# A change to a kernel

A Trainium2 kernel in raw Bass. Each change is traced through the code before it is run; then its result is given, and at the end why.

## The inputs

The reference program's inputs, by name, type and shape:

~~~text
x: float32 [8, 256, 128]
ctx_1024: float32 [8, 64, 128]
mask_SxS2_if1: int32 [256, 64]
mask_BxS2_bk0: bool [8, 64]
L0_xattn_w_sim: float32 [384]
L0_xattn_b_sim: float32 [1]
L0_xattn_W_qv: float32 [512, 128]
L0_xattn_b_qv: float32 [128]
L0_ffn_gate_w: float32 [128, 8]
L0_ffn_gate_b: float32 [8]
L0_ffn_w1: float32 [8, 128, 512]
L0_ffn_b1: float32 [8, 512]
L0_ffn_w2: float32 [8, 512, 128]
L0_ffn_b2: float32 [8, 128]
L1_xattn_Wq: float32 [128, 128]
L1_xattn_bq: float32 [128]
L1_xattn_Wk: float32 [128, 128]
L1_xattn_bk: float32 [128]
L1_xattn_Wv: float32 [128, 128]
L1_xattn_bv: float32 [128]
L1_xattn_Wo: float32 [128, 128]
L1_xattn_bo: float32 [128]
L1_ffn_bn_gamma: float32 [128]
L1_ffn_bn_beta: float32 [128]
L1_ffn_w_q: float32 [2048, 128]
L1_ffn_keys_p: float32 [8, 32, 2, 128]
L1_ffn_down: float32 [8192, 128]
L1_ffn_up: float32 [8192, 128]
L2_xattn_q_w: float32 [128, 128]
L2_xattn_q_b: float32 [128]
L2_xattn_kv_w: float32 [128, 256]
L2_xattn_kv_b: float32 [256]
L2_xattn_proj_w: float32 [128, 128]
L2_xattn_proj_b: float32 [128]
L2_ffn_router_w0: float32 [128, 32]
L2_ffn_wg0: float32 [32, 128, 64]
L2_ffn_wu0: float32 [32, 128, 64]
L2_ffn_wd0: float32 [32, 64, 128]
L2_ffn_router_w1: float32 [128, 32]
L2_ffn_wg1: float32 [32, 128, 64]
L2_ffn_wu1: float32 [32, 128, 64]
L2_ffn_wd1: float32 [32, 64, 128]
L3_xattn_Wq: float32 [128, 1024]
L3_xattn_bq: float32 [1024]
L3_xattn_Wk: float32 [128, 1024]
L3_xattn_bk: float32 [1024]
L3_xattn_Wv: float32 [128, 1024]
L3_xattn_bv: float32 [1024]
L3_xattn_Wo: float32 [1024, 128]
L3_xattn_bo: float32 [128]
L3_xattn_ln_gamma: float32 [128]
L3_xattn_ln_beta: float32 [128]
L3_ffn_gate_w: float32 [64, 128]
L3_ffn_gate_bias: float32 [64]
L3_ffn_We_gate: float32 [64, 128, 64]
L3_ffn_We_up: float32 [64, 128, 64]
L3_ffn_We_down: float32 [64, 64, 128]
L3_ffn_Ws_gate: float32 [128, 64]
L3_ffn_Ws_up: float32 [128, 64]
L3_ffn_Ws_down: float32 [64, 128]
~~~

## The kernel

This version passes the check below. Parts that the changes do not touch are left out, as marked.

~~~python
from contextlib import ExitStack
import concourse.bass as bass
from concourse import mybir
F32 = mybir.dt.float32
F32R = mybir.dt.float32r
BF16 = mybir.dt.bfloat16
I32 = mybir.dt.int32
U32 = mybir.dt.uint32
U8 = mybir.dt.uint8
ALU = mybir.AluOpType
ACT = mybir.ActivationFunctionType
AX = mybir.AxisListType
P = 128
D = 128
B, S, C = 8, 256, 64
T = B * S
NT = T // P
BLK = 512
NB = T // BLK
TPB = BLK // P
# ... lines 21 to 27 left out
PAIRS = 16
NH, NK = 8, 32
NE = NK * NK
# ... lines 31 to 33 left out
        self.eng, self.sem, self.n = eng, sem, 0
# ... lines 35 to 48 left out
def known(n, least):
    return not isinstance(n, int) or n >= least
# ... lines 51 to 76 left out
class Core:
    def __init__(self, nc, ctx, dram):
# ... lines 79 to 88 left out
        self.RB = sb("RB", [P, 16384])
# ... lines 90 to 97 left out
        self.iota = sb("iota", [P, E2])
        self.before = sb("before", [P, G3 * G3])
# ... lines 100 to 102 left out
        self.rows = sb("rows", [P, NROWS])
# ... lines 104 to 106 left out
        self.region = {"RA": self.RA, "RB": self.RB, "RC": self.RC, "XT": self.XT}
        self.PS = ctx.enter_context(nc.psum_tensor("PS", [P, 8, BLK], F32))
# ... lines 109 to 111 left out
    def sem(self, name):
        self.own_sems.append(self.nc.alloc_semaphore(name=name))
        return self.own_sems[-1]
# ... lines 115 to 123 left out
    def row(self, name):
        at, width = ROWS[name]
        return self.rows[:, at:at + width]
def over(ap, axis, n):
# ... lines 128 to 130 left out
    return ap.broadcast_to(shape)
# ... lines 132 to 145 left out
def norm_vector(dve, k, nm, own, loaded=None):
    st, mom = k.stats, k.mom
    mean2, dif, m2, difsq, var, mean, std, rstd = (mom[:, j, :] for j in range(8))
    if not nm.counted:
        for t in range(NT):
            if loaded and t % TPB == 0:
                dve.wait_ge(loaded[t // TPB], 16)
            own.mark(dve.bn_stats(st[:, t, :], nm.src[:, t, :]))
        own.wait()
    own.mark(dve.tensor_tensor(mean2, st[:, :, 1], st[:, :, 4], ALU.add))
    own.mark(dve.tensor_tensor(dif, st[:, :, 1], st[:, :, 4], ALU.subtract))
    own.settle(dve.tensor_tensor(m2, st[:, :, 2], st[:, :, 5], ALU.add))
    own.mark(dve.tensor_scalar(mean, mean2, 0.5, None, ALU.mult))
    own.settle(dve.scalar_tensor_tensor(difsq, dif, D / 4.0, dif, ALU.mult, ALU.mult))
# ... lines 160 to 162 left out
    for t in range(NT):
        dve.tensor_scalar(k.XN[:, t, :], nm.src[:, t, :], mean[:, t:t + 1], rstd[:, t:t + 1],
                          ALU.subtract, ALU.mult).then_inc(nm.xn_ready, 1)
def norm_scalar(act, k, nm, first=None):
# ... lines 167 to 169 left out
    if nm.turn:
        if first:
            first()
        for b in range(NB):
            act.wait_ge(nm.xt_turned, b + 1)
            act.activation(k.XT[:, bass.ts(b, BLK)], k.PS[:, b, :], ACT.Copy).then_inc(nm.xt_ready, 1)
# ... lines 176 to 185 left out
def setup(k):
# ... lines 187 to 194 left out
    k.ctxK = k.RB[0:C, 0:B * D].rearrange("p (b d) -> p b d", b=B)
    k.Wqv = k.RB[:, 1024:1536].rearrange("p (c n) -> p c n", c=4)
# ... lines 197 to 219 left out
def loads(sp, k):
# ... lines 221 to 223 left out
    sp.dma_start(k.rows[:], dram["rows"].broadcast_to([P, NROWS])).then_inc(k.small_loaded, 16)
# ... lines 225 to 235 left out
    sp.dma_start(k.RC[:, 6272:6400].bitcast(I32),
                 dram["mask2"].broadcast_to([P, B * C // 4])).then_inc(k.att_loaded, 16)
# ... lines 238 to 240 left out
    sp.dma_start(k.RC[:, 3584:4608], dram["up"]).then_inc(k.keys_loaded, 16)
# ... lines 242 to 247 left out
def additive_masks(dve, k):
    dve.wait_ge(k.att_loaded, 64)
    dve.tensor_scalar(k.mask1_add, k.mask1, 0, FAR, ALU.is_equal, ALU.mult).then_inc(k.masks_made, 1)
    dve.tensor_scalar(k.mask2_add, k.mask2, 0, FAR, ALU.not_equal, ALU.mult).then_inc(k.masks_made, 1)
def constants(pool, k, own):
    own.settle(pool.iota(k.iota[:], pattern=[[1, E2]], base=0, channel_multiplier=0,
# ... lines 254 to 264 left out
    own.settle(pool.memset(k.before[:], 1.0))
    own.settle(pool.affine_select(out=k.before[:], in_=k.before[:], compare_op=ALU.is_gt, fill=0.0, base=0,
# ... lines 267 to 274 left out
def similarity_attention(k):
    nc, PS, RB = k.nc, k.PS, k.RB
# ... lines 277 to 286 left out
    R = RB[:, 1536:2048]
    w2b = RB[:, 2048:2176]
    sim = RB[:, 2304:3328].rearrange("p (t c) -> p t c", t=NT)
    w14 = RB[:, 3328:4352].rearrange("p (b n) -> p b n", b=B)
    AT = RB[0:C, 4352:6400]
    HQ = RB[:, 6400:8448]
    F3 = RB[:, 8448:10496]
# ... lines 294 to 302 left out
    ones = k.RB[:, 2176:2304]
# ... lines 304 to 306 left out
    with nc.Block() as block:
# ... lines 308 to 319 left out
        def _(dve):
# ... lines 321 to 326 left out
            own.settle(dve.tensor_scalar(R, k.ctxT[:], k.col("w_sim", 2), k.col("w_sim", 0), ALU.mult, ALU.add))
            dve.tensor_scalar(w2b, ones, k.col("w_sim", 1), None, ALU.mult).then_inc(w_ready, 1)
# ... lines 329 to 339 left out
            dve.tensor_tensor(sim, sim, over(qrec, 2, C), ALU.mult).then_inc(a_ready, 1)
            dve.wait_ge(bexp, 1)
            own.settle(dve.reciprocal(brec, bsum))
            dve.tensor_scalar(batt, batt, brec, None, ALU.mult).then_inc(batt_ready, 1)
# ... lines 344 to 348 left out
            for b in range(B):
                ins = dve.scalar_tensor_tensor(w14[:, b, :], k.Wqv[:, 3, :], hc[:, b:b + 1], k.Wqv[:, 0, :],
                                               ALU.mult, ALU.add)
            ins.then_inc(w14_ready, 1)
            for q in range(NB):
                dve.wait_ge(hq_done, q + 1)
                dve.tensor_tensor(F3[:, bass.ts(q, BLK)], k.XT[:, bass.ts(q, BLK)], PS[:, q, :],
                                  ALU.mult).then_inc(f3_ready, 1)
# ... lines 357 to 369 left out
        def _(act):
# ... lines 371 to 376 left out
            for q in range(NB):
                act.activation(AT[:, bass.ts(q, BLK)], PS[0:C, q, :], ACT.Copy).then_inc(at_ready, 1)
            for q in range(NB):
                act.wait_ge(hq_done, q + 1)
                act.wait_ge(f3_ready, q + 1)
                act.activation(HQ[:, bass.ts(q, BLK)], PS[:, q, :], ACT.Copy).then_inc(hq_ready, 1)
# ... lines 383 to 385 left out
            pe.wait_ge(w_ready, 1)
            pe.wait_ge(nm.xt_ready, NB)
            for t in range(NT):
                b = t // 2
                pe.matmul(sim_ps[:, t, :], k.XT[:, bass.ts(t, P)], R[:, bass.ts(b, C)], start=True, stop=False)
                mm = pe.matmul(sim_ps[:, t, :], w2b, k.ctxT[:, bass.ts(b, C)], start=False, stop=True)
            mm.then_inc(sim_ready, 1)
            pe.wait_ge(max_ready, 1)
            for j in range(2):
                mm = pe.transpose(PS[0:B, MT, bass.ts(j, P)], q2[:, j, :], k.identf[:])
            mm.then_inc(mt_ready, 1)
            pe.wait_ge(a_ready, 1)
            for t in range(NT):
                mm = pe.transpose(PS[0:C, t // TPB, bass.ts(t % TPB, P)], sim[:, t, :], k.identf[:])
            mm.then_inc(at_turned, 1)
            pe.wait_ge(batt_ready, 1)
            for j in range(2):
                mm = pe.transpose(PS[:, BC, bass.ts(j, B)], batt[:, bass.ts(j, P)], k.identf[0:B, 0:B])
            mm.then_inc(bc_turned, 1)
            pe.wait_ge(bc_ready, 1)
            for b in range(B):
                for j in range(2):
                    mm = pe.matmul(PS[:, HC, b:b + 1], k.XN[:, 2 * b + j, :], bcol[:, j, b:b + 1],
                                   start=(j == 0), stop=(j == 1))
            mm.then_inc(hc_done, 1)
            pe.wait_ge(k.l0x_loaded, 32)
            for b in range(B):
                pe.wait_ge(at_ready, NB)
                mm = pe.matmul(PS[:, b // 2, bass.ts(b % 2, S)], k.ctxK[:, b, :], AT[:, bass.ts(b, S)],
                               start=True, stop=True)
                if b % 2:
                    mm.then_inc(hq_done, 1)
            pe.wait_ge(w14_ready, 1)
            pe.wait_ge(hq_ready, NB)
            for t in range(NT):
                o = PS[:, 4 + t // TPB, bass.ts(t % TPB, P)]
                pe.matmul(o, k.XT[:, bass.ts(t, P)], w14[:, t // 2, :], start=True, stop=False)
                pe.matmul(o, HQ[:, bass.ts(t, P)], k.Wqv[:, 1, :], start=False, stop=False)
                mm = pe.matmul(o, F3[:, bass.ts(t, P)], k.Wqv[:, 2, :], start=False, stop=True)
                if t % TPB == TPB - 1:
                    mm.then_inc(out_done, 1)
class Step:
    def __init__(self, gate, up, down, bias=0.0, spread=None, fresh=True):
        self.gate, self.up, self.down, self.bias = gate, up, down, bias
        self.spread, self.fresh = spread, fresh
        self.rows = gate.shape[1]
class Experts:
    GATE, UP, SPREAD, ACC, TURN = 0, 2, 4, 6, 7
    def __init__(self, k, name, passes, func):
        self.k, self.passes, self.func = k, passes, func
        self.gate_ready = k.sem(f"{name}_gate_ready")
        self.acted = k.sem(f"{name}_acted")
        self.up_ready = k.sem(f"{name}_up_ready")
# ... lines 439 to 444 stand in the diff
        self.out_added = k.sem(f"{name}_out_added")
        self.paced, self.paced_count = k.sem(f"{name}_paced"), k.sem(f"{name}_paced_count")
        self.K = len(passes[0])
        self.A = [k.RW[:, bass.ts(n, BLK)] for n in range(2)]
        self.M = [k.RW[:, bass.ts(2 + n, BLK)] for n in range(2)]
        self.OT = k.RW[:, bass.ts(4, BLK)]
        self.lag = 3
        self.even = self.K // 4 * 4
        self.HID = [k.RB[:, bass.ts(c % 4 if c < self.even else 4, BLK)] for c in range(self.K)]
        self.no, self.last, n = [], {}, -1
        for c, st in enumerate(passes[0]):
            n += st.spread is not None and st.fresh
            self.no.append(n)
            if st.spread is not None:
                self.last[n] = c
        self.KS = n + 1
    def bank_user(self, j, c):
        if c >= 2 or known(j, 1):
            odd = self.K % 2 and c == 0
            return j * self.K + (0 if odd else c - 1)
        return None
    def slot_user(self, j, c):
        if 4 <= c < self.even:
            return j * self.K + c - 3
        if known(j, 1):
            return j * self.K - self.K + (self.even - 3 + c if c < 4 else c + 1)
        return None
    def spread_user(self, j, n):
        if n >= 2:
            return j * self.K + self.last[n - 2] + 1
        if known(j, 1):
            return j * self.K - self.K + self.last[self.KS - 2 + n] + 1
        return None
    def blocks(self, eng, block):
        for g, steps in enumerate(self.passes):
            before = self.passes[max(g - 1, 0)]
            block(g * NB, 0, g, steps, before)
            with eng.Fori(1, NB) as i:
                block(i + g * NB, i, g, steps, steps)
def wait_user(eng, sem, count):
    if count is not None:
        eng.wait_ge(sem, count)
def experts_tensor(pe, e, r, extra=None):
    k, K, PS = e.k, e.K, e.k.PS
    def down(j, c, st):
        pe.wait_ge(e.weighted, j * K + c + 1)
        pe.matmul(PS[:, e.ACC, :], st.down, e.HID[c][0:st.rows, :], start=(c == 0 and extra is None),
                  stop=(c == K - 1)).then_inc(e.down_done, 1)
    def turn():
        for r in range(TPB):
            mm = pe.transpose(PS[:, e.TURN, bass.ts(r, P)], e.OT[:, bass.ts(r, P)], k.identf[:])
        mm.then_inc(e.out_turned, 1)
    def block(j, i, g, steps, before):
        x = k.XT[:, bass.ts(i, BLK)]
        for c, st in enumerate(steps):
            wait_user(pe, e.acted, e.bank_user(j, c))
            if st.rows < P:
                pe.sem_inc(e.paced, 1)
            pe.matmul(PS[0:st.rows, e.GATE + c % 2, :], st.gate, x, start=True,
                      stop=True).then_inc(e.gate_ready, 1)
            if st.up is not None:
                wait_user(pe, e.multiplied, e.bank_user(j, c))
                if st.rows < P:
                    pe.sem_inc(e.paced, 1)
                pe.matmul(PS[0:st.rows, e.UP + c % 2, :], st.up, x, start=True,
                          stop=True).then_inc(e.up_ready, 1)
            if isinstance(j, int) and j == 0 and c == 0:
                pe.wait_ge(r.wt_ready, r.stores)
# ... lines 513 to 519 stand in the diff
                          stop=True).then_inc(e.spread_ready, 1)
            if c >= e.lag:
                if c == e.lag and known(j, 1):
                    pe.wait_ge(e.acc_read, j)
                if c == e.lag and extra is not None:
                    pe.sem_inc(e.paced, 1)
                    extra(pe, i)
                down(j, c - e.lag, steps[c - e.lag])
            elif known(j, 1):
                down(j - 1, K - e.lag + c, before[K - e.lag + c])
            if c == e.lag + 1 and known(j, 1):
                turn()
    e.blocks(pe, block)
    last = len(e.passes) * NB - 1
    for c in range(K - e.lag, K):
        down(last, c, e.passes[-1][c])
    pe.wait_ge(e.acc_read, last + 1)
    turn()
def experts_scalar(act, e):
    PS, K = e.k.PS, e.K
    def copy_sum(blocks):
        act.wait_ge(e.down_done, blocks * K)
        act.activation(e.OT, PS[:, e.ACC, :], ACT.Copy).then_inc(e.acc_read, 1)
    def block(j, i, g, steps, before):
        for c, st in enumerate(steps):
            act.wait_ge(e.gate_ready, j * K + c + 1)
# ... lines 546 to 551 stand in the diff
    copy_sum(len(e.passes) * NB)
# ... lines 553 to 576 stand in the diff
        dve.tensor_tensor(x, x, PS[:, e.TURN, :], ALU.add).then_inc(e.out_added, 1)
    def count_block(blocks, i):
        if count:
            for r in range(TPB):
                count_tile(dve, k, k.X, i * TPB + r, e.out_added, blocks, e.paced_count)
    def block(j, i, g, steps, before):
        for c, st in enumerate(steps):
            m = j * K + c
            rows = slice(0, st.rows)
# ... lines 586 to 610 stand in the diff
        self.k, self.E, self.G, self.R, self.whole = k, experts, groups, NT * groups, whole
        n = NT * groups * experts
        RB = k.RB
        self.rows = lambda at: RB[:, at:at + n].rearrange("p (r e) -> p r e", e=experts)
        self.L, self.W, self.T1, self.T2 = (self.rows(at) for at in (0, 1024, 2048, 3072))
        self.parts = RB[:, 4096:4096 + n * PARTS // 2].bitcast(BF16).rearrange(
            "p (r a e) -> p r a e", a=PARTS, e=experts)
        self.top = RB[:, 5632:5632 + 8 * self.R].rearrange("p (r j) -> p r j", j=8)
        self.at = RB[:, 5888:5888 + 8 * self.R].bitcast(U32).rearrange("p (r j) -> p r j", j=8)
        self.z = RB[:, 6144:6144 + self.R]
        self.rz = RB[:, 6208:6208 + self.R]
        self.WT = RB[0:PARTS * experts, 6272:6272 + groups * T // 2].bitcast(BF16).rearrange(
            "p (g t) -> p g t", g=groups)
        self.WT32 = RB[0:experts, 8320:8320 + T]
        self.logits_ready = k.sem(f"{name}_logits_ready")
        self.shifted = k.sem(f"{name}_route_shifted")
        self.exped = k.sem(f"{name}_route_exped")
        self.parts_ready = k.sem(f"{name}_parts_ready")
        self.parts_turned = k.sem(f"{name}_parts_turned")
        self.wt_ready = k.sem(f"{name}_wt_ready")
        self.logits = k.PS[:, self.LOGITS:self.LOGITS + 2, :].rearrange("p a f -> p (a f)")[:, 0:n]
        self.stores = 2 * groups + (NB if whole else 0)
        self.parts_bank = 2 if whole else 4
def route_logits(pe, k, r, nm, gate, b):
    w = r.G * r.E
    pe.wait_ge(nm.xt_ready, b + 1)
    for t in range(TPB * b, TPB * (b + 1)):
        mm = pe.matmul(r.logits[:, bass.ts(t, w)], k.XT[:, bass.ts(t, P)], gate, start=True, stop=True)
    if b == NB - 1:
        mm.then_inc(r.logits_ready, 1)
def route_top2(dve, k, r, own, bias, renormalise):
    dve.wait_ge(r.logits_ready, 1)
    lg = r.logits.rearrange("p (r e) -> p r e", e=r.E)
    if bias is None:
        own.settle(dve.tensor_copy(r.L, lg))
    else:
        own.settle(dve.tensor_tensor(r.L, lg, over(bias, 1, r.R), ALU.add))
    for j in range(r.R):
        own.mark(dve.max(r.top[:, j, :], r.L[:, j, :]))
    own.wait()
    dve.tensor_tensor(r.W, r.L, r.top[:, :, 0:1].broadcast_to([P, r.R, r.E]), ALU.subtract).then_inc(r.shifted, 1)
    for j in range(r.R):
        own.mark(dve.max_index(r.at[:, j, :], r.top[:, j, :], r.L[:, j, :]))
    own.wait()
    iota = over(k.iota[:, 0:r.E], 1, r.R)
    own.mark(dve.tensor_tensor(r.T1, iota, r.at[:, :, 0:1].broadcast_to([P, r.R, r.E]), ALU.is_equal))
    own.settle(dve.tensor_tensor(r.T2, iota, r.at[:, :, 1:2].broadcast_to([P, r.R, r.E]), ALU.is_equal))
    own.settle(dve.tensor_tensor(r.T1, r.T1, r.T2, ALU.add))
    dve.wait_ge(r.exped, 1)
    if not renormalise:
        own.settle(dve.tensor_reduce(r.z, r.W, AX.X, ALU.add))
    own.settle(dve.tensor_tensor(r.W, r.W, r.T1, ALU.mult))
    if renormalise:
        own.settle(dve.tensor_reduce(r.z, r.W, AX.X, ALU.add))
    own.settle(dve.reciprocal(r.rz, r.z))
    if not renormalise:
        own.settle(dve.tensor_scalar(r.rz, r.rz, 0.5, None, ALU.mult))
    own.settle(dve.tensor_tensor(r.W, r.W, over(r.rz, 2, r.E), ALU.mult))
    route_parts(dve, r, own)
def route_parts(dve, r, own):
    for h in range(2):
        rows = slice(h * r.R // 2, (h + 1) * r.R // 2)
        w, left, parts = r.W[:, rows, :], r.T1[:, rows, :], r.parts[:, rows, :, :]
# ... lines 674 to 678 left out
def route_exp(act, r):
    act.wait_ge(r.shifted, 1)
    act.activation(r.W, r.W, ACT.Exp).then_inc(r.exped, 1)
def route_turn(pe, k, r):
# ... lines 683 to 690 left out
    if r.whole:
        for t in range(NT):
            mm = pe.transpose(k.PS[0:r.E, 4 + t // TPB, bass.ts(t % TPB, P)], r.W[:, t, :], k.identf[:])
        mm.then_inc(r.parts_turned, 1)
def route_store(act, k, r):
    n, m = PARTS * r.E, 0
    for h in range(2):
        for g in range(r.G):
            m += 1
            act.wait_ge(r.parts_turned, m)
            act.activation(r.WT[:, g, bass.ts(h, T // 2)], k.PB[0:n, r.parts_bank + 2 * g + h, :], ACT.Copy).then_inc(r.wt_ready, 1)
    if r.whole:
        act.wait_ge(r.parts_turned, m + 1)
        for q in range(NB):
            act.activation(r.WT32[:, bass.ts(q, BLK)], k.PS[0:r.E, 4 + q, :], ACT.Copy).then_inc(r.wt_ready, 1)
def gelu_experts(k):
# ... lines 707 to 710 left out
    steps = [Step(chunk(w1, c), None, chunk(w2, c),
                  bias=k.col("b1_0", c), spread=(k.one_sel[:, c // K0, :], 0), fresh=(c % K0 == 0))
             for c in range(E0 * K0)]
    ex = Experts(k, "l0f", [steps], ACT.Gelu)
    vec = k.sem("l0f_vector")
    def bias2(pe, i):
        pe.matmul(k.PS[:, ex.ACC, :], k.b2_0, r.WT32[:, bass.ts(i, BLK)], start=True, stop=False)
    with k.nc.Block() as block:
# ... lines 719 to 722 left out
        def _(dve):
# ... lines 724 to 726 left out
            experts_vector(dve, ex)
        @block.scalar
        def _(act):
            norm_scalar(act, k, nm)
            route_exp(act, r)
            act.preload_act_table(ex.func)
            route_store(act, k, r)
            experts_scalar(act, ex)
        @block.tensor
        def _(pe):
# ... lines 737 to 739 left out
            experts_tensor(pe, ex, r, extra=bias2)
# ... lines 741 to 749 left out
def heads_attention(k, hd, bias_row, weights_loaded, before=None, after=None):
    nc, PS = k.nc, k.PS
# ... lines 752 to 762 left out
    Kall = k.RB[:, 0:8192].rearrange("p (b h c) -> p b h c", b=B, h=H)
    Kflat = k.RB[:, 0:8192].rearrange("p (b n) -> p b n", b=B)
    VW = k.RB[:, 8192:16384].rearrange("p (b c n) -> p b c n", b=B, n=D)
    VWflat = k.RB[:, 8192:16384].rearrange("p (b n) -> p b n", b=B)
# ... lines 767 to 782 left out
    with nc.Block() as block:
        if before is not None:
            @block.sync
            def _(sp):
                before(sp)
        @block.vector
        def _(dve):
            own = Tally(dve, vec)
            dve.tensor_tensor(masked_bk.rearrange("p (n h) -> p n h", n=NC), over(hd.bk_all, 2, HPC),
                              over(hd.head_mask, 1, NC), ALU.mult).then_inc(bk_masked, 1)
# ... lines 793 to 797 left out
            for n, (c, heads) in enumerate(key_jobs):
                if n % 2 == 0:
                    dve.wait_ge(k_ready, n + 1)
                    for h in heads:
                        ins = dve.tensor_scalar(Kall[:, :, c * HPC + h, :], key_bank(n), hd.bk(c),
                                                hd.head_mask[:, h:h + 1], ALU.add, ALU.mult)
# ... lines 804 to 812 left out
            def step(n, r):
# ... lines 814 to 816 left out
                if known(n, 4):
# ... lines 818 to 822 left out
                if known(n, 1):
# ... lines 824 to 826 left out
                if known(n, 3):
                    add_out(n - 3)
                if known(n, 4):
# ... lines 830 to 845 left out
        def _(act):
# ... lines 847 to 852 left out
            def store_vw(b):
                act.wait_ge(vw_ready, b + 1)
                act.activation(VWflat[:, b, :], vw_ps[b % 2], ACT.Copy).then_inc(vw_stored, 1)
            norm_scalar(act, k, nm, first=store_values)
            act.wait_ge(bk_masked, 1)
            for n, (c, heads) in enumerate(key_jobs):
# ... lines 859 to 875 left out
            def step(n, r, ahead):
# ... lines 877 to 879 left out
                if known(n, 1):
                    act.wait_ge(out_ready, n)
                act.activation(PT, turn_ps, ACT.Copy).then_inc(p_stored, 1)
# ... lines 883 to 896 left out
        def _(pool):
            k.clear_last(pool)
            pool.wait_ge(v_biased, NC)
            def spread_values(b, r):
                if known(b, 2):
# ... lines 902 to 910 left out
                pool.tensor_tensor(o, v, m, ALU.mult).then_inc(v_spread, 1)
            rolled(pool, B, 2, spread_values)
            with pool.Fori(0, NT // 4) as i:
                for r in range(4):
                    pool.wait_ge(summed, i * 4 + r + 1)
                    sv = SS[r].rearrange("p (h c) -> p h c", c=C)
                    pool.tensor_tensor(sv, sv, over(rec[r], 2, C), ALU.mult).then_inc(normed, 1)
# ... lines 918 to 920 left out
        def _(pe):
# ... lines 922 to 937 left out
            for n, (c, heads) in enumerate(key_jobs):
# ... lines 939 to 942 left out
            def make_q(b, slot, j, ahead=False):
                if not ahead:
                    pe.wait_ge(q_stored, b * JOBS + j)
                elif j >= 2:
# ... lines 947 to 952 left out
            def scores(n, b, r):
# ... lines 954 to 956 left out
                if known(n, 2):
                    pe.wait_ge(shifted, n - 1)
                masked = hd.mask is not None
                if NC == 1:
                    for half in range(2):
                        mm = pe.matmul(to[:, bass.ts(half, BLK)], q(0), Kflat[:, b, bass.ts(half, BLK)],
                                       start=True, stop=not masked)
                        if masked:
                            m = hd.mask[:, r % 2, :] if hd.per_tile else hd.mask[:, b, :]
                            mm = pe.matmul(to[:, bass.ts(half, BLK)].rearrange("p (h c) -> p h c", c=C),
# ... lines 967 to 971 left out
            def turn(n, r):
                pe.wait_ge(normed, n + 1)
                if known(n, 1):
# ... lines 975 to 978 left out
            def output(n, b):
                pe.wait_ge(p_stored, n + 1)
                if known(n, 1):
# ... lines 982 to 986 left out
            def step(n, r, ahead):
# ... lines 988 to 994 left out
                if known(n, 1):
# ... lines 996 to 1025 left out
def narrow_attention(k, n, wa, mask, per_tile, before=None):
# ... lines 1027 to 1034 left out
    heads_attention(k, hd, f"bo{n}", [(k.att_loaded, 64), (k.masks_made, 2)], before)
def attention_1(k):
    narrow_attention(k, 1, k.Wa[0], k.mask1_add, True)
def product_keys(k):
    nc, PS, RA, RB, RC = k.nc, k.PS, k.RA, k.RB, k.RC
# ... lines 1040 to 1051 left out
    up = RC[:, 3584:4608].rearrange("p (n c) -> p n c", n=8)
    Wf = RC[:, 4608:5120]
    zT = RB[:, :].rearrange("p (n t) -> p n t", n=8)
    A = [RA[:, bass.ts(h, NE)] for h in range(NH)]
    Ssb = [k.RW[:, bass.ts(r, 512)] for r in range(2)]
    M = [k.RW[:, bass.ts(1 + r, 1024)] for r in range(2)]
# ... lines 1058 to 1065 left out
    def pair_scores(r, h):
        s0 = over(Ssb[r][:, bass.ts(h, NK)], 2, NK)
        s1 = over(Ssb[r][:, bass.ts(NH + h, NK)], 1, NK)
        return A[h].rearrange("p (a b) -> p a b", a=NK), s0, s1
    with nc.Block() as block:
        @block.vector
        def _(dve):
            own = Tally(dve, vec)
            norm_vector(dve, k, nm, own)
            for q in range(NB):
                dve.wait_ge(nm.xt_ready, q + 1)
                own.mark(dve.bn_stats(bn[:, bass.ts(q, 6)], k.XT[:, bass.ts(q, BLK)]))
# ... lines 1078 to 1081 left out
            own.settle(dve.tensor_tensor(scale[:, 0:1], brstd[:, 0:1], k.col("gamma"), ALU.mult))
            own.settle(dve.tensor_tensor(tmp[:, 0:1], scale[:, 0:1], mv[:, 0:1], ALU.mult))
# ... lines 1084 to 1096 left out
            def weigh(n, r, q):
                dve.wait_ge(g_turned, (n + 1) * NH)
                dve.wait_ge(z_stored, (q + 1) * 8)
                if known(n, 2):
                    dve.wait_ge(out_ready, n - 1)
                dve.tensor_tensor(M[r].rearrange("p (c t) -> p c t", c=8), gt.rearrange("p (c t) -> p c t", c=8),
                                  zT[:, :, bass.ts(n, P)], ALU.mult).then_inc(m_ready, 1)
# ... lines 1104 to 1106 left out
            def step(n, t, q):
                r = t % 2
                picks(n, r)
                if known(n, 2):
                    add_out(n - 2)
                if known(n, 1):
                    weigh(n - 1, 1 - r, q if t else q - 1)
                for h in range(NH):
                    dve.wait_ge(sig_ready, n * NH + h + 1)
                    dve.scalar_tensor_tensor(A[h], A[h], v8[:, h, 7:8], SG[h % 2], ALU.is_ge,
                                             ALU.mult).then_inc(g_ready, 1)
# ... lines 1118 to 1126 left out
            weigh(NT - 1, 1, NB - 1)
            add_out(NT - 1)
        @block.scalar
        def _(act):
            act.wait_ge(wf_ready, 1)
            act.activation(Wf, PS[:, WF, :], ACT.Copy).then_inc(wf_stored, 1)
# ... lines 1133 to 1136 left out
            def gelu(m, c, q):
                act.wait_ge(z_ready, m + 1)
                act.activation(zT[:, c, bass.ts(q, BLK)], PS[:, Z + c % 2, :], ACT.Gelu).then_inc(z_stored, 1)
            def batch_normed(n, r):
                if known(n, 2):
# ... lines 1142 to 1144 left out
            def store_s(n, r):
                act.wait_ge(s_ready, n + 1)
                if known(n, 2):
                    act.wait_ge(added, (n - 1) * NH)
                act.activation(Ssb[r], PS[:, SP, :], ACT.Copy).then_inc(s_stored, 1)
            def sigmoid(n, h):
                act.wait_ge(added, n * NH + h + 1)
                if known(n, 1) or h >= 2:
                    act.wait_ge(g_ready, n * NH + h - 1)
                act.activation(SG[h % 2], A[h], ACT.Sigmoid).then_inc(sig_ready, 1)
# ... lines 1155 to 1174 left out
        def _(pool):
            k.clear_last(pool)
            def step(n, t, q):
                r = t % 2
                pool.wait_ge(s_stored, n + 1)
                for h in range(NH):
                    if known(n, 1):
# ... lines 1182 to 1185 left out
        def _(pe):
# ... lines 1187 to 1193 left out
            def project(m, c, q):
                if known(m, 2):
                    pe.wait_ge(z_stored, m - 1)
                pe.matmul(PS[:, Z + c % 2, :], downT[:, c, :], k.XT[:, bass.ts(q, BLK)], start=True,
                          stop=True).then_inc(z_ready, 1)
            def halves(n, r, z=None):
                pe.wait_ge(xb_ready, n + 1)
                if z is not None:
                    pe.wait_ge(z_stored, z)
                pe.matmul(PS[:, SP, :], xb[r], Wf, start=True, stop=True).then_inc(s_ready, 1)
            def turn(n, r, h):
                pe.wait_ge(g_ready, n * NH + h + 1)
                for c in range(8):
                    mm = pe.matmul(gt[:, bass.ts(c, P)], A[h][:, bass.ts(c, P)], k.identf[:],
# ... lines 1208 to 1210 left out
            def output(n, r):
                pe.wait_ge(m_ready, n + 1)
                if known(n, 1):
                    pe.wait_ge(out_added, n)
                for c in range(8):
                    mm = pe.matmul(PS[:, OUT, 0:D], M[r][:, bass.ts(c, P)], up[:, c, :],
                                   start=(c == 0), stop=(c == 7))
                mm.then_inc(out_ready, 1)
            def step(n, t, q):
                r = t % 2
                last = isinstance(n, int) and n + TPB >= NT
                if not isinstance(n, int) or n + 1 < NT:
                    halves(n + 1, 1 - r, 8 * NB if last else n * 2 + 8)
                if not last:
                    if known(n, 2):
                        pe.wait_ge(out_added, n - 1)
                    project(n * 2 + 8, 2 * t, q + 1)
                for h in range(4):
                    turn(n, r, h)
                if not last:
                    pe.wait_ge(s_stored, n + 2)
                    project(n * 2 + 9, 2 * t + 1, q + 1)
                for h in range(4, NH):
                    turn(n, r, h)
                if not last:
                    pe.wait_ge(z_stored, n * 2 + 10)
                if known(n, 1):
                    output(n - 1, 1 - r)
            halves(0, 0)
            pe.wait_ge(s_stored, 1)
            for c in range(8):
                project(c, c, 0)
            run_tiles(pe, step)
            output(NT - 1, 1)
def attention_2(k):
    def load(sp):
        sp.wait_ge(k.l0f_loaded, 64)
        for g in range(2):
            for n, m in enumerate("gud"):
                sp.dma_start(k.RA[:, 6144 * g + 2048 * n:6144 * g + 2048 * (n + 1)],
                             k.dram[f"w{m}2_{g}"]).then_inc(k.l2f_loaded, 16)
    narrow_attention(k, 2, k.Wa[1], k.mask2_add, False, before=load)
def silu_experts(k):
    nm, r = Norm(k, "l2f", k.X, counted=True), Route(k, "l2f", E2, 2)
    n = E2 * FH
    passes = []
    for g in range(2):
        w = [k.RA[:, bass.ts(3 * g + m, n)] for m in range(3)]
        chunk = lambda a, c: a[:, bass.ts(c, P)]
        passes.append([Step(chunk(w[0], c), chunk(w[1], c), chunk(w[2], c), spread=(k.pair_sel[:, c, :], g))
                       for c in range(PAIRS)])
    ex = Experts(k, "l2f", passes, ACT.Silu)
    vec = k.sem("l2f_vector")
    with k.nc.Block() as block:
        @block.sync
        def _(sp):
            sp.wait_ge(k.l2f_loaded, 96)
            sp.wait_ge(ex.acc_read, NB)
            for n, m in enumerate("qkvo"):
                sp.dma_start(k.RA[:, bass.ts(n, 1024)], k.dram[f"w{m}3"]).then_inc(k.l3x_loaded, 16)
# ... lines 1271 to 1276 stand in the diff
            norm_vector(dve, k, nm, own)
            route_top2(dve, k, r, own, None, renormalise=False)
            experts_vector(dve, ex)
        @block.scalar
        def _(act):
            norm_scalar(act, k, nm)
            route_exp(act, r)
            act.preload_act_table(ex.func)
            route_store(act, k, r)
            experts_scalar(act, ex)
        @block.tensor
        def _(pe):
            pe.wait_ge(k.l2f_loaded, 96)
            norm_tensor(pe, k, nm, behind=lambda b: route_logits(pe, k, r, nm, k.gates[:, 0:2 * E2], b))
            route_turn(pe, k, r)
            experts_tensor(pe, ex, r)
class PostNorm:
    def __init__(self, k):
        self.k, self.nm, self.shifted = k, Norm(k, "l3y", k.XN, turn=False, counted=True), k.sem("l3y_shifted")
    def vector(self, dve, own, out_added):
        k = self.k
        dve.wait_ge(out_added, NT)
        norm_vector(dve, k, self.nm, own)
        dve.wait_ge(self.nm.xn_ready, NT)
        own.settle(dve.tensor_tensor(k.XN[:], k.XN[:], over(k.row("ln_gamma"), 1, NT), ALU.mult))
        dve.wait_ge(self.shifted, 1)
        dve.tensor_tensor(k.X[:], k.X[:], k.XN[:], ALU.add)
    def scalar(self, act):
        norm_scalar(act, self.k, self.nm)
    def gpsimd(self, pool):
        k = self.k
        pool.tensor_tensor(k.X[:], k.X[:], over(k.row("ln_beta"), 1, NT), ALU.add).then_inc(self.shifted, 1)
def attention_3(k):
    def load(sp):
        sp.wait_ge(k.keys_loaded, 64)
        sp.wait_ge(k.att_loaded, 64)
        sp.dma_start(k.RC[:, 0:4096], k.dram["wg3"]).then_inc(k.l3f_loaded, 16)
        sp.dma_start(k.RC[:, 4096:8192], k.dram["wu3"]).then_inc(k.l3f_loaded, 16)
        sp.dma_start(k.RC[:, 8192:8256], k.dram["wgs3"]).then_inc(k.l3f_loaded, 16)
        sp.dma_start(k.RC[:, 8256:8320], k.dram["wus3"]).then_inc(k.l3f_loaded, 16)
        sp.dma_start(k.RC[0:FH, 8320:8448], k.dram["wds3"]).then_inc(k.l3f_loaded, 16)
    w = [k.RA[:, bass.ts(n, 1024)] for n in range(4)]
    chunk = lambda a: lambda c: a[:, bass.ts(c, P)]
    QT = [k.RA[:, bass.ts(2 + r, 2048)].rearrange("p (c q) -> p c q", c=8) for r in range(2)]
    VT = k.RA[:, 8192:12288].rearrange("p (c n) -> p c n", c=8)
    hd = Heads("l3x", 8, chunk(w[0]), chunk(w[1]), chunk(w[2]), chunk(w[3]),
               lambda c: k.col("bq3", c), lambda c: k.col("bk3", c), lambda c: k.col("bv3", c),
               64 ** -0.5, k.head2[:], QT, VT, w[1:3],
               k.cols[:, COLS["bk3"][0]:COLS["bk3"][0] + 8], counted=True)
    heads_attention(k, hd, "bo3", [(k.l3x_loaded, 64)], before=load, after=PostNorm(k))
def route_grouped(dve, k, r, own):
    full = lambda a: a.rearrange("p r e -> p (r e)")
    tokens = lambda a: full(a).rearrange("p (t e) -> p t e", e=E3)
    groups = lambda a: full(a).rearrange("p (g e) -> p g e", e=GE)
    four = lambda a: full(a).rearrange("p (t g h) -> p t g h", g=G3, h=G3)
    small = k.RB[:, 8320:8320 + 8 * NT * G3].rearrange("p (n g) -> p n g", n=8)
# ... lines 1333 to 1335 left out
    own.settle(dve.tensor_tensor(tokens(r.L), tokens(r.W), over(k.row("gate_bias"), 1, NT), ALU.add))
# ... lines 1337 to 1344 left out
        best_two, second_two = halves(best), halves(second)
        best, second, worse = places
        own.mark(dve.tensor_tensor(best, *best_two, ALU.max))
        own.mark(dve.tensor_tensor(worse, *best_two, ALU.min))
        own.settle(dve.tensor_tensor(second, *second_two, ALU.max))
        own.settle(dve.tensor_tensor(second, second, worse, ALU.max))
    own.settle(dve.tensor_tensor(total, best, second, ALU.add))
    mine, others = over(pg(total), 3, G3), over(pg(total), 2, G3)
    own.mark(dve.tensor_tensor(four(r.T1), others, mine, ALU.is_gt))
    own.settle(dve.tensor_tensor(four(r.T2), others, mine, ALU.is_equal))
    own.settle(dve.tensor_tensor(full(r.T2).rearrange("p (t n) -> p t n", t=NT),
                                 full(r.T2).rearrange("p (t n) -> p t n", t=NT), over(k.before[:], 1, NT), ALU.mult))
    own.settle(dve.tensor_tensor(full(r.T1), full(r.T1), full(r.T2), ALU.add))
    own.settle(dve.tensor_reduce(rank, groups(r.T1), AX.X, ALU.add))
    own.settle(dve.tensor_scalar(low, rank, TG - 0.5, FAR, ALU.is_gt, ALU.mult))
    own.settle(dve.tensor_tensor(groups(r.T1), groups(r.L), over(low, 2, GE), ALU.add))
    for t in range(NT):
        own.mark(dve.max(r.top[:, t, :], tokens(r.T1)[:, t, :]))
    own.wait()
    for t in range(NT):
        own.mark(dve.match_replace(tokens(r.T2)[:, t, :], r.top[:, t, :], tokens(r.T1)[:, t, :], -3.0e38))
    own.wait()
    own.settle(dve.tensor_tensor(full(r.T1), full(r.T1), full(r.T2), ALU.not_equal))
    own.settle(dve.tensor_tensor(full(r.W), full(r.W), full(r.T1), ALU.mult))
    z, rz = r.z[:, 0:NT], r.rz[:, 0:NT]
    own.settle(dve.tensor_reduce(z, tokens(r.W), AX.X, ALU.add))
    own.settle(dve.tensor_scalar(z, z, 1e-20, None, ALU.add))
    own.settle(dve.reciprocal(rz, z))
    own.settle(dve.tensor_scalar(rz, rz, 2.5, None, ALU.mult))
    own.settle(dve.tensor_tensor(tokens(r.W), tokens(r.W), over(rz, 2, E3), ALU.mult))
    route_parts(dve, r, own)
def grouped_experts(k):
    nm, r = Norm(k, "l3f", k.X), Route(k, "l3f", E2, 2)
    n = E3 * FH
    down = k.RB[:, 12288:16384]
    gate, up = k.RC[:, 0:n], k.RC[:, n:2 * n]
    chunk = lambda a, c: a[:, bass.ts(c, P)]
    steps = [Step(chunk(gate, c), chunk(up, c), chunk(down, c), spread=(k.pair_sel[:, c % PAIRS, :], c // PAIRS))
             for c in range(2 * PAIRS)]
    own = k.RC[:, 2 * n:2 * n + 2 * FH]
    steps.append(Step(own[:, 0:FH], own[:, FH:2 * FH], k.RC[0:FH, 2 * n + 2 * FH:2 * n + 2 * FH + D]))
    out_stored = k.lasting_sem("out_stored")
    ex = Experts(k, "l3f", [steps], ACT.Silu)
    vec = k.sem("l3f_vector")
    with k.nc.Block() as block:
        @block.sync
        def _(sp):
            sp.dma_start(down, k.dram["wd3"]).then_inc(k.l3d_loaded, 16)
            ov = k.out.rearrange("b (j p) d -> p (b j) d", p=P)
            for q in range(NB):
                sp.wait_ge(ex.out_added, q + 1)
                tiles = slice(TPB * q, TPB * (q + 1))
                sp.dma_start(ov[:, tiles, :], k.X[:, tiles, :]).then_inc(out_stored, 16)
            sp.wait_ge(out_stored, 16 * NB)
# ... lines 1399 to 1404 stand in the diff
            norm_vector(dve, k, nm, own)
            route_grouped(dve, k, r, own)
            experts_vector(dve, ex, count=False)
        @block.scalar
        def _(act):
            norm_scalar(act, k, nm)
            act.wait_ge(r.logits_ready, 1)
            act.activation(r.W.rearrange("p r e -> p (r e)"), r.logits, ACT.Sigmoid).then_inc(r.exped, 1)
            act.preload_act_table(ex.func)
            route_store(act, k, r)
            experts_scalar(act, ex)
        @block.tensor
        def _(pe):
            pe.wait_ge(k.l3f_loaded, 80)
            pe.wait_ge(k.l3d_loaded, 16)
            norm_tensor(pe, k, nm, behind=lambda b: route_logits(pe, k, r, nm, k.gates[:, 2 * E2:2 * E2 + E3], b))
            route_turn(pe, k, r)
            experts_tensor(pe, ex, r)
LAYERS = [similarity_attention, gelu_experts, attention_1, product_keys, attention_2, silu_experts,
          attention_3, grouped_experts]
def program(nc, dram, out):
    with ExitStack() as ctx:
        k = Core(nc, ctx, dram)
        setup(k)
        k.out = out
        for layer in LAYERS:
            layer(k)
def layouts(v):
    import numpy as np
    a = {}
    c = lambda z: np.ascontiguousarray(z)
    ctx = v["ctx_1024"]
    a["x"] = c(v["x"].reshape(T, D))
    a["ctxT"] = c(ctx.reshape(B * C, D).T)
    a["ctxK"] = c(ctx.transpose(1, 0, 2))
    a["Wqv"] = c(v["L0_xattn_W_qv"].reshape(4, D, D).transpose(1, 0, 2))
    a["w1_0"] = c(v["L0_ffn_w1"].transpose(1, 0, 2))
    a["w2_0"] = c(v["L0_ffn_w2"].reshape(E0, K0, P, D).transpose(2, 0, 1, 3))
    a["b2_0"] = c(v["L0_ffn_b2"])
    a["gw0"] = c(v["L0_ffn_gate_w"])
    a["wa1"] = c(np.stack([v[f"L1_xattn_W{m}"].T for m in "qkvo"], axis=1))
    kv = v["L2_xattn_kv_w"]
    a["wa2"] = c(np.stack([v["L2_xattn_q_w"], kv[:, :D], kv[:, D:], v["L2_xattn_proj_w"]], axis=1))
    a["mask1"] = c(v["mask_SxS2_if1"].reshape(2, P, C).transpose(1, 0, 2))
    a["mask2"] = c(v["mask_BxS2_bk0"].reshape(1, B * C)).view(np.int32)
    a["w_q"] = c(v["L1_ffn_w_q"].reshape(2 * NH, P, D).transpose(1, 0, 2).reshape(P, 2 * NH * D))
    a["keysT"] = c(v["L1_ffn_keys_p"].transpose(3, 2, 0, 1).reshape(P, 2 * NH * NK))
    a["downT"] = c(v["L1_ffn_down"][:NE].T)
    a["up"] = c(v["L1_ffn_up"][:NE].reshape(NE // P, P, D).transpose(1, 0, 2).reshape(P, NE // P * D))
    for g in range(2):
        a[f"wg2_{g}"] = c(v[f"L2_ffn_wg{g}"].transpose(1, 0, 2).reshape(D, E2 * FH))
        a[f"wu2_{g}"] = c(v[f"L2_ffn_wu{g}"].transpose(1, 0, 2).reshape(D, E2 * FH))
        a[f"wd2_{g}"] = c(v[f"L2_ffn_wd{g}"].reshape(PAIRS, P, D).transpose(1, 0, 2).reshape(P, PAIRS * D))
# ... lines 1458 to 1474 left out
    a["rows"] = c(np.concatenate([v["L0_xattn_b_qv"], v["L1_xattn_bo"], v["L2_xattn_proj_b"], v["L3_xattn_bo"],
# ... lines 1476 to 1492 left out
~~~

## The check

Each version is built for the chip and then run in the instruction-level simulator with its race detector on. The run must end, and the outputs must be finite and agree with the reference within bounds. A version can fail by a data race, a semaphore race, a deadlock, NaN or inf, wrong values, a read of memory that it has not written, or a refusal by the build. The simulator fills memory that was never written with NaN and refuses most reads of bytes that still belong to an earlier tile. The race detector takes semaphore waits and drains, with what follows from them, as order. Queue order serves between TensorE's matmuls and transposes, except in the row-tile case below; on another engine it does not order a compute instruction's write after an earlier compute instruction's read, whatever the distance. It also counts as data races, when nothing orders them, two engines on one PSUM bank and 32-partition quadrant, reads included; two matmuls from different row tiles of one tiling mode into one bank and quadrant; and two Pool instructions in which different Q7 cores both read or both write the same 16 partitions, the cores being counted from each operand's start partition. A wait on an engine's compute instruction covers its earlier compute instructions. Most reads of SBUF or PSUM bytes last written under another tensor's name are refused, padding included.

## Change 1, to the kernel above

~~~diff
--- before.py
+++ after.py
@@ -439,6 +439,9 @@
         self.multiplied = k.sem(f"{name}_multiplied")
         self.spread_ready = k.sem(f"{name}_spread_ready")
         self.weighted = k.sem(f"{name}_weighted")
+        self.spread_stored = k.sem(f"{name}_spread_stored")
+        self.gated = passes[0][0].up is not None
+        self.W = [k.RB[:, bass.ts(20 + n, BLK)] for n in range(2)]
         self.down_done = k.sem(f"{name}_down_done")
         self.acc_read = k.sem(f"{name}_acc_read")
         self.out_turned = k.sem(f"{name}_out_turned")
@@ -513,7 +516,11 @@
             if st.spread is not None and st.fresh:
                 n = e.no[c]
                 sel, group = st.spread
-                wait_user(pe, e.weighted, e.spread_user(j, n))
+                if e.gated:
+                    if n >= 2 or known(j, 1):
+                        pe.wait_ge(e.spread_stored, j * e.KS + n - 1)
+                else:
+                    wait_user(pe, e.weighted, e.spread_user(j, n))
                 if e.spread_user(j, n) is not None and sel.shape[0] <= 32:
                     pe.sem_inc(e.paced, 1)
                 pe.matmul(PS[:, e.SPREAD + n % 2, :], sel, r.WT[:, group, bass.ts(i, BLK)], start=True,
@@ -546,6 +553,11 @@
             wait_user(act, e.multiplied if st.up is not None else e.weighted, e.bank_user(j, c))
             act.activation(e.A[c % 2][0:st.rows, :], PS[0:st.rows, e.GATE + c % 2, :], e.func,
                            bias=st.bias).then_inc(e.acted, 1)
+            if e.gated and st.spread is not None:
+                act.wait_ge(e.spread_ready, j * e.KS + e.no[c] + 1)
+                wait_user(act, e.weighted, e.spread_user(j, e.no[c]))
+                act.activation(e.W[e.no[c] % 2], PS[:, e.SPREAD + e.no[c] % 2, :],
+                               ACT.Copy).then_inc(e.spread_stored, 1)
             if c == e.lag and known(j, 1):
                 copy_sum(j)
     e.blocks(act, block)
@@ -553,24 +565,10 @@
 def experts_vector(dve, e, count=True):
     k, PS, K = e.k, e.k.PS, e.K
     def weigh(j, c, st):
-        hid = e.HID[c][0:st.rows, :]
         wait_user(dve, e.down_done, e.slot_user(j, c))
-        if st.up is None:
-            dve.wait_ge(e.acted, j * K + c + 1)
-            a = e.A[c % 2][0:st.rows, :]
-        else:
-            dve.wait_ge(e.multiplied, j * K + c + 1)
-            a = e.M[c % 2][0:st.rows, :]
-        if st.spread is None:
-            dve.tensor_copy(hid, a).then_inc(e.weighted, 1)
-        else:
-            dve.wait_ge(e.spread_ready, j * e.KS + e.no[c] + 1)
-            dve.tensor_tensor(hid, a, PS[:, e.SPREAD + e.no[c] % 2, :], ALU.mult).then_inc(e.weighted, 1)
-    def weigh_before(j, c, steps, before):
-        if c >= 1:
-            weigh(j, c - 1, steps[c - 1])
-        elif known(j, 1):
-            weigh(j - 1, K - 1, before[K - 1])
+        dve.wait_ge(e.acted, j * K + c + 1)
+        dve.wait_ge(e.spread_ready, j * e.KS + e.no[c] + 1)
+        dve.tensor_tensor(e.HID[c], e.A[c % 2], PS[:, e.SPREAD + e.no[c] % 2, :], ALU.mult).then_inc(e.weighted, 1)
     def add_sum(block, i):
         dve.wait_ge(e.out_turned, block)
         x = k.X[:, bass.ts(i, TPB), :].rearrange("p t d -> p (t d)")
@@ -586,25 +584,33 @@
             if st.up is None:
                 weigh(j, c, st)
             else:
-                if e.K % 2 and c == 0:
-                    weigh_before(j, c, steps, before)
                 dve.wait_ge(e.acted, m + 1)
                 dve.wait_ge(e.up_ready, m + 1)
                 wait_user(dve, e.weighted, e.bank_user(j, c))
                 dve.tensor_tensor(e.M[c % 2][rows, :], e.A[c % 2][rows, :], PS[rows, e.UP + c % 2, :],
                                   ALU.mult).then_inc(e.multiplied, 1)
-                if not (e.K % 2 and c == 0):
-                    weigh_before(j, c, steps, before)
             if c == e.lag + 2 and known(j, 1):
                 add_sum(j, (NB - 1) if isinstance(i, int) else i - 1)
             if c == e.lag + 3 and g == len(e.passes) - 1 and not isinstance(i, int):
                 count_block(j, i - 1)
     e.blocks(dve, block)
     last = len(e.passes) * NB - 1
-    if e.passes[-1][K - 1].up is not None:
-        weigh(last, K - 1, e.passes[-1][K - 1])
     add_sum(last + 1, NB - 1)
     count_block(last + 1, NB - 1)
+def experts_gpsimd(pool, e):
+    def block(j, i, g, steps, before):
+        for c, st in enumerate(steps):
+            rows = slice(0, st.rows)
+            wait_user(pool, e.down_done, e.slot_user(j, c))
+            pool.wait_ge(e.multiplied, j * e.K + c + 1)
+            hid, m = e.HID[c][rows, :], e.M[c % 2][rows, :]
+            if st.spread is None:
+                one = e.k.iota[rows, 1:2].broadcast_to([st.rows, BLK])
+                pool.tensor_tensor(hid, m, one, ALU.mult).then_inc(e.weighted, 1)
+            else:
+                pool.wait_ge(e.spread_stored, j * e.KS + e.no[c] + 1)
+                pool.tensor_tensor(hid, m, e.W[e.no[c] % 2], ALU.mult).then_inc(e.weighted, 1)
+    e.blocks(pool, block)
 class Route:
     LOGITS = 4
     def __init__(self, k, name, experts, groups, whole=False):
@@ -1271,6 +1277,7 @@
         @block.gpsimd
         def _(pool):
             k.clear_last(pool)
+            experts_gpsimd(pool, ex)
         @block.vector
         def _(dve):
             own = Tally(dve, vec)
@@ -1399,6 +1406,7 @@
         @block.gpsimd
         def _(pool):
             k.clear_last(pool)
+            experts_gpsimd(pool, ex)
         @block.vector
         def _(dve):
             own = Tally(dve, vec)
~~~

### Trace

1. Hunks in order.
 - Hunk 1 (`Experts.__init__`): new semaphore `spread_stored`, flag `gated`, and two buffers `W` at `k.RB[:, bass.ts(20 + n, BLK)]`, columns 10240:10752 and 10752:11264.
 - Hunk 2 (`experts_tensor`): before a spread matmul into bank 4 + n % 2, a gated layer waits on `spread_stored`; otherwise still on `weighted`.
 - - Hunk 3 (`experts_scalar`): after each gated activation whose step has a spread, a Copy from the SPREAD bank into `W[n % 2]`.
 - Hunk 4 (`experts_vector`): `weigh` serves only ungated steps; `weigh_before` and the trailing weigh go.
 - Hunk 5: the vector loop keeps the M product only; new `experts_gpsimd` writes HID from M and W.
 - Hunks 6 and 7: Pool calls it in `silu_experts` and `grouped_experts`.

2. Does `W` overlap live RB bytes? HID takes slots 0 to 4, columns 0:2560. The route buffers: L, W, T1, T2 lie in 0:4096; `parts` starts at 4096, `top` at 5632, `WT` is 6272:8320 with groups = 2, and `WT32` (8320:10368) is written only if `whole`, which neither gated layer sets. In the grouped layer `small` starts at 8320 with 8·NT·G3 columns; `four` splits 32 experts of a row group into G3·G3 pairs over 1024/NT = 64 columns, so G3 = 8 and it ends at 9344. `down` is 12288:16384. So 10240:11264 is free in both. The gelu layer makes the views but never uses them, since its `up` is None. RB does not grow.

3. Are the Pool operands legal? M, W, HID and `iota` are SBUF; Pool never touches PSUM, which the Trainium skill's PSUM page forbids it. The spread is moved by ScalarE, which may read PSUM. All operands start at partition 0, 128 or 64 rows, so the same Q7 core serves the same partitions in every instruction. `e.k.iota[rows, 1:2]` is column 1 of a pattern `[[1, E2]]`, base 0, channel_multiplier 0: the value 1, written and settled in `constants`. So the last grouped step, rows = 64, multiplies by one and equals the old copy.

4. Indices. In l2f K = 16, every step is fresh, so `no[c]` = c and KS = 16. In l3f K = 33, KS = 32 (the last step has no spread), even = 32, HID slot 4 only for c = 32.

5. Is a W buffer overwritten before Pool has read it? Act waits `weighted` at `spread_user(j, n)`. For n = 5, j = 0: last[3] + 1 = 4, so step 3 weighted, the previous user of W[1]. For j = 1, n = 0 in l3f: 33 − 33 + last[30] + 1 = 31, step 30 weighted, the previous user of W[0]. n = 1 gives 32, step 31. KS is even, so parity carries over. For l2f j = 1, n = 0: 15, step 14. Closed by `wait_user(act, e.weighted, ...)`; Pool's matching read waits `spread_stored` at j·KS + no + 1.

6. Is the SPREAD bank rewritten while ScalarE reads it? PE waits `spread_stored` at j·KS + n − 1. n = 2, j = 0: 1, so copy 0 is done. j = 1, n = 0 in l3f: 31, copies 0 to 30 done; n = 1: 32, copy 31. Each leaves the wanted bank read. The first two matmuls have no wait, but bank 4 held `logits` and the turned parts: `pe.wait_ge(r.wt_ready, r.stores)` at j = 0, c = 0 precedes them. Vector no longer reads these banks in the expert loop of a gated layer. The condition for the wait equals `spread_user` not None.

7. M between Vector and Pool: Vector writes M[c % 2] after `weighted` at `bank_user`. c = 2, j = 0: 1, step 0 read. c = 0, j = 1, K = 33: 33, step 32, which also used M[0]; c = 1: 33, covering step 31. For K = 16, c = 0: 15, step 14; c = 1: 16, step 15. Pool's read waits `multiplied` at jK + c + 1. This wait existed on Vector as a self wait and now orders two engines. A[c % 2] is still freed by `multiplied`.

8. HID: Pool waits `down_done` at `slot_user`. c = 4, j = 0: 1, step 0's down. c = 0, j = 1, K = 33: 33 − 33 + 29 = 29, step 28's down, the last user of slot 0. c = 32, j = 1: 33, step 32's down. PE reads HID after `weighted`, now a Pool increment attached to the write. For the first writes, HID 0:2560 overlays r.L, r.W and r.T1. Pool first waits `multiplied` ≥ 1, posted by Vector after all its routing, and a wait covers its earlier instructions. ScalarE's r.W work was itself awaited by Vector through `exped`. PE's turning reads lie in `parts`, at 4096 and above. No unordered access remains.

9. Does removing Vector's `down_done` wait uncover something? Vector's remaining writes are M (step 7), X in `add_sum`, gated by `out_turned`, and in l2f the statistics in `count_block`. TURN's next overwrite at c = 4 of block j + 1 follows PE waits on `multiplied` counts posted after `add_sum` at c = 5 of block j. That chain is intact.

10. Cycle test, middle trip c. Act at c waits `spread_ready` c; PE reaches that matmul after gate (`acted` c − 2), up (`multiplied` c − 2), `spread_stored` c − 2 and the earlier down(c − 4). None needs act's copy c. Act also needs step c − 2 weighted: Pool needs `multiplied` c − 2, copy c − 2, and down c − 6, which PE issues at step c − 3. All precede.
 First trip: PE waits `wt_ready`, which act posts in `route_store` before entering the blocks.

11. Block boundary, K = 33. PE at (1, 0) needs `acted` ≥ 33 and `multiplied` ≥ 33: Vector's step 32 waits `weighted` 31, step 30, supplied by act's copy 30. Vector at (1, 0) waits `weighted` 33; Pool's step 32 needs only `multiplied` 33 in block 0. No ring. At c = 3 of j = 1, act finishes copy 3 (PE issues spread 3 before its `acc_read` wait), then `copy_sum(1)` waits `down_done` 33, issued by PE at c = 2. Copy 3 needs step 1 weighted: Pool's `slot_user(1, 1)` is 30, posted by PE's down at (1, 0), K − 3 = 30 giving 31. No cycle.

12. Last trip and pass change. l2f enters pass 1 at j = 4 as an int, with the same formulas. At the end PE drains down for the last three steps awaiting `weighted`, and Pool supplies step K − 1 in its own loop, so the removed tail weigh has a successor; `acc_read` then releases the last turn.

13. Semaphores: `weighted` has one incrementing engine per layer (Vector in gelu, Pool when gated), `spread_stored` only act. `clear_last` runs before Pool's loop; its body is left out, as is how many semaphores are free. The gelu `weigh` keeps its waits on `down_done`, `acted` and `spread_ready`; its steps all have 128 rows and a spread, so the shortened code does the same.

14. Values: HID = (A·up)·spread as before, in the same order of products. No fault was found. The riskiest new access is act overwriting `W[n % 2]` across blocks, closed by `wait_user(act, e.weighted, e.spread_user(j, e.no[c]))`. What remains open is only unseen allocation limits. The forecast is a pass.

Verdict before the run: it passes the check (chance of passing: 88 in 100).

### Result

The version passed the check. It also gave the right result on a Trainium2 chip.

## Why change 1 passed

A near version failed with a data race:

~~~text
RaceCondition: Single-core race (core 0)
WRITE(RB) without proper synchronization with prior op READ(RB) which is PE instruction #3106, but this WRITE is only synchronized with PE instructions through #3102.
Prior Instruction I-8971 :  PE Matmult wait:S[l2f_spread_stored]>=R[PE_tmp_8936] out=[dt.float32@PS_set+2560:[[4096, 128], [1, 512]]] in=[dt.bfloat16@RB_set:R[PE_tmp_8955][[32768, 96], [1, 512]], dt.bfloat16@pair_sel_set+128:[[2048, 96], [1, 128]]] start_tensor_calc=True stop_tensor_calc=True tile_size=(128, 128) tile_position=(0, 0)  update:S[l2f_spread_ready]++1
[cut]
~~~

From that version to this one:

~~~diff
--- before.py
+++ after.py
@@ -442,5 +442,5 @@
         self.spread_stored = k.sem(f"{name}_spread_stored")
         self.gated = passes[0][0].up is not None
-        self.W = [k.RB[:, bass.ts(16 + n, BLK)] for n in range(2)]
+        self.W = [k.RB[:, bass.ts(20 + n, BLK)] for n in range(2)]
         self.down_done = k.sem(f"{name}_down_done")
         self.acc_read = k.sem(f"{name}_acc_read")
~~~

The easiest place to break is where the new `W` buffers sit. The code decides it: `self.W = [k.RB[:, bass.ts(20 + n, BLK)] for n in range(2)]` puts them at columns 10240:11264 of RB. That is above HID (0:2560), WT (6272:8320) and the grouped layer's `small` (8320:9344), and below `down` (12288:16384). WT must stay whole while the experts run, since every spread matmul reads `r.WT[:, group, ...]`.

The near version used `16 + n`, so `W[0]` was 8192:8704 and covered WT's last 128 columns, the tail of group 1. Its message names a READ of RB by an `l2f` matmul with `pair_sel_set+128` (step 1), output at `PS_set+2560` (bank 5), waiting on `l2f_spread_stored`: a spread matmul reading WT. The WRITE is given only as RB; likely it is ScalarE's `ACT.Copy` into `W[0]`. Order alone would not have saved that version: the copies of pass 0 would overwrite weights that pass 1 reads in its last block (not run).

The reuse of W is ordered too: Pool waits on `spread_stored` before reading, and ScalarE on `weighted` at `e.spread_user(j, e.no[c])` before rewriting. The rule that an engine's write races with another engine's unordered read of the same bytes comes from the check and the message. This version's chip result was right.

The trace in hindsight. The forecast was right. Step 2 decided it, by placing 10240:11264 clear of WT, `small` and `down`; steps 5 to 8 closed the reuse of W, the SPREAD banks, M and HID. Step 2 has one false phrase, "splits 32 experts of a row group into G3·G3 pairs": `four` works on the 64 values of a token (1024/16), which does give G3 = 8 and the end at 9344. Step 11 misplaces a post: the count 30 that `slot_user(1, 1)` asks for comes from step 29's down, issued at (0, 32), before the down at (1, 0) that gives 31; its conclusion stands. Step 1 puts the removal of the trailing weigh in hunk 4, while the diff has it in hunk 5. Step 14 names the rewrite of W across blocks as riskiest; the near run shows the placement was at least as fragile. Step 8's account of PE's turning reads rests on left-out lines of `route_turn`; step 13 left open `clear_last` and the number of free semaphores, and the pass settles both for this build.

To carry over. When a change carves a new buffer out of a shared scratch tensor, compute its column range and compare it with every view still read during that phase, here the packed bf16 `WT` ending at column 8320.
